# A change to a kernel

A Trainium2 kernel in Tile for eight cores. Each change is traced through the code before it is run; then its result is given, and at the end why.

## The inputs

From the reference program:

~~~python
kernel_name = 'mk_decoder_preln_d1_seqx_r4_672255'
~~~

The reference program's inputs, by name, type and shape, before any split over the cores:

~~~text
x: bfloat16 [32, 112, 256]
ctx_1024: bfloat16 [32, 375, 256]
L0_attn_W_qkv: bfloat16 [256, 768]
L0_attn_W_out: bfloat16 [256, 256]
L0_xattn_Wq: bfloat16 [256, 256]
L0_xattn_Wkv: bfloat16 [256, 512]
L0_xattn_Wo: bfloat16 [256, 256]
L0_xattn_rel_bias: bfloat16 [32, 16]
L0_ffn_router_w: bfloat16 [8, 256]
L0_ffn_gate_w: bfloat16 [8, 256, 512]
L0_ffn_gate_b: bfloat16 [8, 512]
L0_ffn_up_w: bfloat16 [8, 256, 512]
L0_ffn_up_b: bfloat16 [8, 512]
L0_ffn_down_w: bfloat16 [8, 512, 256]
L0_ffn_down_b: bfloat16 [8, 256]
~~~

## The kernel

This version passes the check below.

~~~python
import numpy as np
import ml_dtypes
import concourse.bass as bass
from concourse import mybir
BF = mybir.dt.bfloat16
F32 = mybir.dt.float32
AF = mybir.ActivationFunctionType
OP = mybir.AluOpType
AX = mybir.AxisListType
PSUM = bass.MemoryType.PSUM
B, S, D, KC, H = 4, 112, 256, 375, 16
T = B * S
CH = [(0, 128), (128, 128), (256, 119)]
RUNS = [[15, 0], [14, 21], [13, 48], [12, 66], [11, 80], [10, 89], [9, 96], [8, 100], [7, 104], [6, 105], [5, 106],
        [4, 107], [3, 108], [2, 109], [1, 110], [0, 111], [17, 112], [18, 113], [19, 114], [20, 115], [21, 116],
        [22, 117], [23, 118], [24, 119], [25, 123], [26, 127], [27, 134], [28, 143], [29, 157], [30, 175], [31, 202]]
NF = 512
NWARM = 8
RC_LO, RC_HI = 1e-25, 1e20
MULC = (0, 1, 2)
ORDER = [8 * g + 2 * r + p for r in range(4) for g in range(2) for p in range(2)]
def input_shard_spec():
    sh = (("core_a", "core_b", "hbm"), None, None)
    return {"x": sh, "ctx_1024": sh}
def _table(parts):
    off, o = {}, 0
    for n, a in parts.items():
        off[n] = (o, a.shape[1])
        o += a.shape[1]
    return np.concatenate(list(parts.values()), 1).astype(ml_dtypes.bfloat16), off
def _consts():
    c = {}
    c["ident"] = np.eye(128, dtype=np.float32)
    j = np.zeros((128, 112), np.float32)
    j[np.arange(112), 111 - np.arange(112)] = 1
    c["rev"] = j
    k = np.arange(128)[:, None]
    q = np.arange(112)[None, :]
    c["cmask"] = np.where((k <= q) & (k > q - 64), 0.0, -1e30).astype(np.float32)
    d = {}
    oh = np.zeros((32, NF), np.float32)
    for n, (bk, i0) in enumerate(RUNS):
        i1 = RUNS[n + 1][1] if n + 1 < len(RUNS) else NF
        oh[bk, i0:i1] = 1
    d["oh"] = oh
    return _table(c), _table(d)
def kernel(tc, ins, outs):
    nc = tc.nc
    (cb_np, off), (db_np, off2) = _consts()
    cdram = nc.inline_tensor(cb_np, name="cbtab")
    ddram = nc.inline_tensor(db_np, name="dbtab")
    fscr = [nc.dram_tensor(f"fscr{i}", [H, NF], BF) for i in range(2)]
    x, ctx = ins["x"], ins["ctx_1024"]
    V, A, G, PE = nc.vector, nc.scalar, nc.gpsimd, nc.tensor
    with tc.tile_pool(name="per", bufs=1) as per, tc.tile_pool(name="wk", bufs=3) as wk:
        x_sb = per.tile([S, B, D], BF, name="x_sb")
        nc.sync.dma_start(out=x_sb[:], in_=x.rearrange("b s d -> s b d"))
        relb = per.tile([32, H], BF, name="relb")
        nc.scalar.dma_start(out=relb[:], in_=ins["L0_xattn_rel_bias"][:, :])
        cb2 = per.tile([32, db_np.shape[1]], BF, name="cb2")
        nc.scalar.dma_start(out=cb2[:], in_=ddram[:, :])
        cb = per.tile([128, cb_np.shape[1]], BF, name="cb")
        nc.scalar.dma_start(out=cb[:], in_=cdram[:, :])
        wqkv = per.tile([128, 2, 768], BF, name="wqkv")
        nc.sync.dma_start(out=wqkv[:], in_=ins["L0_attn_W_qkv"].rearrange("(k p) n -> p k n", p=128))
        A.preload_act_table_set("natural_log_exp_and_others")
        ctx_sb = per.tile([128, 12, D], BF, name="ctx_sb")
        cf = ctx.rearrange("b k d -> (b k) d")
        nc.sync.dma_start(out=ctx_sb[:, 0:4, :], in_=cf[0:512, :].rearrange("(c p) d -> p c d", p=128))
        wkv = per.tile([128, 2, 512], BF, name="wkv")
        nc.sync.dma_start(out=wkv[:], in_=ins["L0_xattn_Wkv"].rearrange("(k p) n -> p k n", p=128))
        w256 = {}
        for n in ["L0_xattn_Wq", "L0_attn_W_out", "L0_xattn_Wo"]:
            w256[n] = per.tile([128, 2, 256], BF, name=n)
            nc.sync.dma_start(out=w256[n][:], in_=ins[n].rearrange("(k p) n -> p k n", p=128))
        nc.sync.dma_start(out=ctx_sb[:, 4:8, :], in_=cf[512:1024, :].rearrange("(c p) d -> p c d", p=128))
        nc.sync.dma_start(out=ctx_sb[:, 8:11, :], in_=cf[1024:1408, :].rearrange("(c p) d -> p c d", p=128))
        nc.sync.dma_start(out=ctx_sb[:92, 11, :], in_=cf[1408:1500, :])
        rw = per.tile([8, D], BF, name="rw")
        nc.sync.dma_start(out=rw[:], in_=ins["L0_ffn_router_w"][:, :])
        gbr = per.tile([64, 128], BF, name="gbr")
        nc.sync.dma_start(out=gbr[:32, :], in_=ins["L0_ffn_gate_b"].rearrange("e (c p) -> (e c) p", p=128))
        nc.sync.dma_start(out=gbr[32:, :], in_=ins["L0_ffn_up_b"].rearrange("e (c p) -> (e c) p", p=128))
        db = per.tile([8, D], BF, name="db")
        nc.sync.dma_start(out=db[:], in_=ins["L0_ffn_down_b"][:, :])
        wg = per.tile([128, 8, 2, 512], BF, name="wg")
        wu = per.tile([128, 8, 2, 512], BF, name="wu")
        wd = per.tile([128, 8, 4, 256], BF, name="wd")
        def C(n, p=128):
            o, w = off[n]
            return cb[:p, o:o + w]
        def C2(n, p=32):
            o, w = off2[n]
            return cb2[:p, o:o + w]
        ident, rev, cm0 = C("ident"), C("rev", 112), C("cmask", S)
        warm = per.tile([128, 512], BF, name="warm")
        V.memset(warm[:], 0.0)
        rcall = per.tile([S, 8, H], F32, name="rcall")
        ones = per.tile([S, S], BF, name="ones")
        G.memset(ones[:], 1.0)
        ysb = {0: per.tile([S, 2 * D + 16], BF, name="y0"), 2: per.tile([S, 2 * D], BF, name="y2")}
        every = {0: per.tile([S, 8, 2 * D + 16], BF, name="every0"), 2: per.tile([S, 8, 2 * D], BF, name="every2")}
        G.memset(ysb[0][:, 2 * D:], 0.0)
        eps = per.tile([128, 1], F32, name="eps")
        V.memset(eps[:], 1e-5)
        identf = per.tile([112, 112], F32, name="identf")
        va = per.tile([S, B, H, 17], BF, name="va")
        vx = per.tile([128, B, 3, H, 17], BF, name="vx")
        ctxT = per.tile([128, 2, 1536], BF, name="ctxT")
        kxT = per.tile([128, 2, 1536], BF, name="kxT")
        G.memset(va[:, :, :, 16:17], 1.0)
        G.memset(vx[:, :, :, :, 16:17], 1.0)
        G.memset(ctxT[:, :, 1500:], 0.0)
        NP = 5
        Pbuf = [per.tile([128, H * S + 16], BF, name=f"P{i}") for i in range(NP)]
        for p in Pbuf:
            G.memset(p[:, H * S:], 0.0)
        pcount = [0]
        EBm = per.tile([128, 3, H, S], BF, name="EBm")
        x2 = per.tile([S, B, D], F32, name="x2")
        x3 = per.tile([S, B, D], F32, name="x3")
        wqm = per.tile([128, 2, 2, 256], BF, name="wqm")
        wxm = per.tile([128, 2, 2, 256], BF, name="wxm")
        G.memset(wqm[:], 0.0)
        G.memset(wxm[:], 0.0)
        q2 = per.tile([128, 2, B, 2, S], BF, name="q2")
        kT = per.tile([128, 2, T], BF, name="kT")
        xnT = per.tile([128, 2, T], BF, name="xnT")
        xn3T = per.tile([128, 2, T], BF, name="xn3T")
        rwT = per.tile([128, 2, 8], F32, name="rwT")
        gub = per.tile([128, 64], F32, name="gub")
        gates = per.tile([S, B, 8], F32, name="gates")
        gT = per.tile([8, B, 128], BF, name="gT")
        G.memset(gT[:], 0.0)
        def newton_rsqrt(dst, var, tag, n):
            vv = wk.tile([S, n], F32, name="nv" + tag)
            t1 = wk.tile([S, n], F32, name="nt" + tag)
            I32 = mybir.dt.int32
            V.tensor_scalar(out=vv[:], in0=var, scalar1=1e-5, scalar2=None, op0=OP.add)
            V.tensor_scalar(out=t1[:].bitcast(I32), in0=vv[:].bitcast(I32), scalar1=1, scalar2=None, op0=OP.logical_shift_right)
            V.tensor_scalar(out=dst.bitcast(I32), in0=t1[:].bitcast(I32), scalar1=-1, scalar2=0x5F3759DF, op0=OP.mult, op1=OP.add)
            for _ in range(3):
                V.tensor_tensor(out=t1[:], in0=dst, in1=dst, op=OP.mult)
                V.scalar_tensor_tensor(out=t1[:], in0=t1[:], scalar=-0.5, in1=vv[:], op0=OP.mult, op1=OP.mult)
                V.scalar_tensor_tensor(out=dst, in0=t1[:], scalar=1.5, in1=dst, op0=OP.add, op1=OP.mult)
        E = mybir.EngineType
        from contextlib import ExitStack
        with ExitStack() as es:
            pM = es.enter_context(tc.tile_pool(name="pM", bufs=2, space=PSUM))
            pO = es.enter_context(tc.tile_pool(name="pO", bufs=2, space=PSUM))
            es2 = ExitStack()
            pS = es2.enter_context(tc.tile_pool(name="pS", bufs=2, space=PSUM))
            def misc(shape, dt):
                return pM.tile(shape, dt, name="misc")
            evi = [0]
            def evac(out, in_, eng=None):
                if eng is None:
                    eng = "AV"[evi[0] % 2]
                    evi[0] += 1
                (A.copy if eng == "A" else V.tensor_copy)(out=out, in_=in_)
            for i in range(2 * NWARM):
                wt = pS.tile([128, 2, 512], F32, name="Sp")
                wr = warm[:] if i < NWARM else x_sb[:, 0:2].rearrange("p b d -> p (b d)")
                PE.matmul(wt[:, 0, :], lhsT=wr[:, 0:128], rhs=wr, start=True, stop=True)
            relp = per.tile([32, 4, 2, 2], BF, name="relp")
            V.tensor_copy(out=relp[:], in_=relb[:].rearrange("b (g r p) -> b r g p", g=2, r=4, p=2))
            ft = misc([H, NF], F32)
            PE.matmul(ft[:], lhsT=relp[:].rearrange("b r g p -> b (r g p)"), rhs=C2("oh"), start=True, stop=True)
            fsb = per.tile([H, 2, NF], BF, name="fsb")
            A.copy(out=fsb[:, 0], in_=ft[:])
            A.activation(out=fsb[:, 1], in_=ft[:], func=AF.Exp)
            for i in range(2):
                nc.sync.dma_start(out=fscr[i][:, :], in_=fsb[:, i])
            for c, (o, n) in enumerate(CH):
                nc.sync.dma_start(out=EBm[:n, c], in_=bass.AP(tensor=fscr[int(c in MULC)], offset=o, ap=[[1, n], [NF, H], [1, S]]))
            for e in range(8):
                nc.sync.dma_start(out=wg[:, e], in_=ins["L0_ffn_gate_w"][e].rearrange("(k p) f -> p k f", p=128))
                nc.sync.dma_start(out=wu[:, e], in_=ins["L0_ffn_up_w"][e].rearrange("(k p) f -> p k f", p=128))
                nc.sync.dma_start(out=wd[:, e], in_=ins["L0_ffn_down_w"][e].rearrange("(k p) f -> p k f", p=128))
            st1 = per.tile([S, B, 6], F32, name="st1")
            mv1 = per.tile([S, B, 2], F32, name="mv1")
            rs1 = per.tile([S, B], F32, name="rs1")
            for b in range(B):
                V.bn_stats(out=st1[:, b], in_=x_sb[:, b])
            for b in range(B):
                V.bn_aggr(out=mv1[:, b], in_=st1[:, b])
            A.activation(out=rs1[:], in_=mv1[:, :, 1], func=AF.Ln, bias=eps[:S, :], scale=1.0)
            A.activation(out=rs1[:], in_=rs1[:], func=AF.Exp, scale=-0.5)
            xn1 = per.tile([S, B, D], BF, name="xn1")
            for bb in range(2):
                tp = misc([128, 2, 2, S], BF)
                for i in range(2):
                    b = 2 * bb + i
                    xn = xn1[:, b]
                    V.tensor_scalar(out=xn, in0=x_sb[:, b], scalar1=mv1[:, b, 0:1], scalar2=rs1[:, b:b + 1], op0=OP.subtract, op1=OP.mult)
                    for k in range(2):
                        PE.transpose(tp[:, k, i, :], xn[:, 128 * k:128 * k + 128], ident[:S, :S])
                evac(xnT[:, :, 2 * bb * S:2 * (bb + 1) * S], tp[:].rearrange("p k i s -> p k (i s)"))
            for k in range(2):
                for par in range(2):
                    eng = V if k == 0 else G
                    eng.tensor_copy(out=wqm[:, par, k].rearrange("p (h j d) -> p h j d", j=2, d=16)[:, :, par],
                                    in_=wqkv[:, k, 0:256].rearrange("p (h j d) -> p h j d", j=2, d=16)[:, :, par])
                    G.tensor_copy(out=wxm[:, par, k].rearrange("p (h j d) -> p h j d", j=2, d=16)[:, :, par],
                                  in_=w256["L0_xattn_Wq"][:, k].rearrange("p (h j d) -> p h j d", j=2, d=16)[:, :, par])
            def qkv_q(g, par):
                ps = (pO.tile([128, 512], F32, name="O") if par else misc([128, 512], F32))
                for k in range(2):
                    PE.matmul(ps[:, :T], lhsT=wqm[:, par, k, 128 * g:128 * g + 128], rhs=xnT[:, k, :], start=k == 0, stop=k == 1)
                evac(q2[:, g, :, par, :], ps[:, :T].rearrange("p (b s) -> p b s", b=B))
            def qkv_k(g):
                ps = misc([128, 512], F32)
                for k in range(2):
                    PE.matmul(ps[:, :T], lhsT=wqkv[:, k, 256 + 128 * g:384 + 128 * g], rhs=xnT[:, k, :], start=k == 0, stop=k == 1)
                evac(kT[:, g, :], ps[:, :T])
            def qkv_v(bb):
                ps = misc([S, 2, D], F32)
                for i in range(2):
                    b = 2 * bb + i
                    for k in range(2):
                        PE.matmul(ps[:, i], lhsT=xnT[:, k, b * S:(b + 1) * S], rhs=wqkv[:, k, 512:], start=k == 0, stop=k == 1)
                evac(va[:, 2 * bb:2 * bb + 2, :, 0:16], ps[:].rearrange("p i (h d) -> p i h d", h=H))
            for g in range(2):
                for par in range(2):
                    qkv_q(g, par)
                qkv_k(g)
            def ctx_tr(i4):
                tp = misc([128, 2, 4, 128], BF)
                for j in range(4):
                    i = 4 * i4 + j
                    n = 128 if i < 11 else 92
                    for k in range(2):
                        PE.transpose(tp[:, k, j, :n], ctx_sb[:n, i, 128 * k:128 * k + 128], ident[:n, :n])
                w = 512 if i4 < 2 else 476
                evac(ctxT[:, :, 512 * i4:512 * i4 + w], tp[:].rearrange("p k j s -> p k (j s)")[:, :, :w], "V")
            def ctx_k(i, g):
                o = 512 * i
                ps = misc([128, 512], F32)
                for k in range(2):
                    PE.matmul(ps[:], lhsT=wkv[:, k, 128 * g:128 * g + 128], rhs=ctxT[:, k, o:o + 512], start=k == 0, stop=k == 1)
                evac(kxT[:, g, o:o + 512], ps[:], "A")
            vxf = vx[:].rearrange("p b c h d -> p (b c) h d")
            def ctx_v(j):
                ps = misc([128, 2, D], F32)
                for ii in range(2):
                    b, c = divmod(2 * j + ii, 3)
                    o = b * KC + CH[c][0]
                    for k in range(2):
                        PE.matmul(ps[:, ii], lhsT=ctxT[:, k, o:o + 128], rhs=wkv[:, k, 256:], start=k == 0, stop=k == 1)
                evac(vxf[:, 2 * j:2 * j + 2, :, 0:16], ps[:].rearrange("p i (h d) -> p i h d", h=H), "A")
            def ctx_gen():
                for i in range(3):
                    ctx_tr(i)
                    yield
                    for g in range(2):
                        ctx_k(i, g)
                        yield
                    for j in ((0,), (1, 2), (3, 4, 5))[i]:
                        ctx_v(j)
                        yield
            def bias_gen():
                V.tensor_copy(out=identf[:], in_=ident[:112, :112])
                tb = misc([128, 2, 8], BF)
                for k in range(2):
                    PE.transpose(tb[:, k, :], rw[:, 128 * k:128 * k + 128], ident[:8, :8])
                V.tensor_copy(out=rwT[:], in_=tb[:])
                yield
                tb = misc([128, 64], BF)
                PE.transpose(tb[:], gbr[:], ident[:64, :64])
                V.tensor_copy(out=gub[:], in_=tb[:])
                yield
            def transp(src, dst, perm, eng):
                tp = misc([128, 2, S], BF)
                for k in range(2):
                    PE.transpose(tp[:, k, :], src[:, 128 * k:128 * k + 128], perm)
                evac(dst, tp[:], eng)
            def normalise(O, idx):
                On = wk.tile([S, D], BF, name="On")
                rc = rcall[:, idx]
                V.reciprocal(out=rc, in_=O[:S, :, 16])
                V.tensor_tensor(out=On[:].rearrange("p (h d) -> p h d", h=H), in0=O[:S, :, 0:16],
                                in1=rc.unsqueeze(2).to_broadcast([S, H, 16]), op=OP.mult)
                return On
            def outproj(OT, w, res, dst):
                ps = misc([S, D], F32)
                for k in range(2):
                    PE.matmul(ps[:], lhsT=OT[:, k, :], rhs=w256[w][:, k, :], start=k == 0, stop=k == 1)
                V.tensor_tensor(out=dst, in0=ps[:], in1=res, op=OP.add)
            def stats(src, tag):
                st = wk.tile([S, 6], F32, name="st" + tag)
                mv = wk.tile([S, 2], F32, name="mv" + tag)
                V.bn_stats(out=st[:], in_=src)
                V.bn_aggr(out=mv[:], in_=st[:])
                return mv
            qxs = [per.tile([128, 2, 2, S], BF, name=f"qx{b}") for b in range(B)]
            def chain_S(b, O, On=None):
                On = On or normalise(O, b)
                yield
                OT = wk.tile([128, 2, S], BF, name="OT")
                transp(On, OT[:], ident[:S, :S], "V")
                yield
                outproj(OT, "L0_attn_W_out", x_sb[:, b], x2[:, b])
                mv = stats(x2[:, b], "2")
                rs = wk.tile([S, 1], F32, name="rs2")
                A.activation(out=rs[:], in_=mv[:, 1:2], func=AF.Ln, bias=eps[:S, :], scale=1.0)
                A.activation(out=rs[:], in_=rs[:], func=AF.Exp, scale=-0.5)
                yield
                xn = wk.tile([S, D], BF, name="xn")
                V.tensor_scalar(out=xn[:], in0=x2[:, b], scalar1=mv[:, 0:1], scalar2=rs[:, 0:1], op0=OP.subtract, op1=OP.mult)
                yield
                xnT2 = wk.tile([128, 2, S], BF, name="xnT2")
                transp(xn, xnT2[:], rev, "V")
                yield
                ps = misc([128, 2, 2, S], F32)
                for g in range(2):
                    for par in range(2):
                        for k in range(2):
                            PE.matmul(ps[:, g, par], lhsT=wxm[:, par, k, 128 * g:128 * g + 128], rhs=xnT2[:, k, :], start=k == 0, stop=k == 1)
                evac(qxs[b][:], ps[:], "V")
                yield
            def chain_X(b, O, On=None):
                On = On or normalise(O, 4 + b)
                yield
                OT = wk.tile([128, 2, S], BF, name="OT")
                transp(On, OT[:], rev, "V")
                yield
                outproj(OT, "L0_xattn_Wo", x2[:, b], x3[:, b])
                mv = stats(x3[:, b], "3")
                yield
                rs = wk.tile([S, 1], F32, name="rs3")
                if b < 2:
                    A.activation(out=rs[:], in_=mv[:, 1:2], func=AF.Ln, bias=eps[:S, :], scale=1.0)
                    A.activation(out=rs[:], in_=rs[:], func=AF.Exp, scale=-0.5)
                else:
                    newton_rsqrt(rs[:], mv[:, 1:2], "3", 1)
                xf = wk.tile([S, D], F32, name="xf")
                V.tensor_scalar(out=xf[:], in0=x3[:, b], scalar1=mv[:, 0:1], scalar2=rs[:, 0:1], op0=OP.subtract, op1=OP.mult)
                yield
                tp = misc([128, 2, S], F32)
                for k in range(2):
                    PE.transpose(tp[:, k, :], xf[:, 128 * k:128 * k + 128], identf[:])
                xfT = wk.tile([128, 2, S], F32, name="xfT", bufs=4)
                evac(xfT[:], tp[:], "A")
                G.tensor_copy(out=xn3T[:, :, b * S:(b + 1) * S], in_=xfT[:])
                yield
                if b < 2 or not fast[0]:
                    yield from route(b, xfT)
                else:
                    routes.append(route(b, xfT))
            def route(b, xfT):
                lg = misc([S, 8], F32)
                for k in range(2):
                    PE.matmul(lg[:], lhsT=xfT[:, k, :], rhs=rwT[:, k, :], start=k == 0, stop=k == 1)
                m8 = wk.tile([S, 8], F32, name="m8")
                V.max(out=m8[:], in_=lg[:])
                lgs = wk.tile([S, 8], F32, name="lgs")
                V.tensor_scalar(out=lgs[:], in0=lg[:], scalar1=m8[:, 0:1], scalar2=None, op0=OP.subtract)
                mk = wk.tile([S, 8], F32, name="mk")
                V.tensor_scalar(out=mk[:], in0=lg[:], scalar1=m8[:, 1:2], scalar2=None, op0=OP.is_ge)
                ex = wk.tile([S, 8], F32, name="ex")
                zs = wk.tile([S, 1], F32, name="zs")
                if b < 2:
                    A.activation(out=ex[:], in_=lgs[:], func=AF.Exp, accum_out=zs[:])
                    yield
                else:
                    th = wk.tile([S, 8], F32, name="th")
                    dn = wk.tile([S, 8], F32, name="dn")
                    A.activation(out=th[:], in_=lgs[:], func=AF.Tanh, scale=0.5)
                    yield
                    V.tensor_scalar(out=dn[:], in0=th[:], scalar1=-1.0, scalar2=1.0, op0=OP.mult, op1=OP.add)
                    V.reciprocal(out=dn[:], in_=dn[:])
                    V.scalar_tensor_tensor(out=ex[:], in0=th[:], scalar=1.0, in1=dn[:], op0=OP.add, op1=OP.mult)
                    V.tensor_reduce(out=zs[:], in_=ex[:], axis=AX.X, op=OP.add)
                em = wk.tile([S, 8], F32, name="em")
                V.tensor_tensor(out=em[:], in0=mk[:], in1=ex[:], op=OP.mult)
                sm = wk.tile([S, 1], F32, name="sm")
                V.tensor_reduce(out=sm[:], in_=em[:], axis=AX.X, op=OP.add)
                V.scalar_tensor_tensor(out=sm[:], in0=zs[:], scalar=1e-9, in1=sm[:], op0=OP.mult, op1=OP.add)
                V.reciprocal(out=sm[:], in_=sm[:])
                V.tensor_scalar(out=gates[:, b], in0=em[:], scalar1=sm[:, 0:1], scalar2=None, op0=OP.mult)
                yield
                gp = misc([8, S], F32)
                PE.transpose(gp[:], gates[:, b], identf[:])
                V.tensor_copy(out=gT[:, b, :S], in_=gp[:])
                yield
            units = [("S", b, 0) for b in range(B)] + [("X", b, c) for b in range(B) for c in range(3)]
            Ps, Os, Sps = {}, {}, {}
            def score(hs):
                kind, b, c = units[hs // 2]
                t = hs % 2
                Sp = pS.tile([128, 2, 512], F32, name="Sp")
                Sps[hs] = Sp
                n = S if kind == "S" else CH[c][1]
                addb = kind == "S" or c not in MULC
                if addb:
                    for rr in range(2):
                        bb = cm0.unsqueeze(1).to_broadcast([S, 4, S]) if kind == "S" else EBm[:n, c, 8 * t + 4 * rr:8 * t + 4 * rr + 4]
                        PE.matmul(Sp[:, rr, :448].rearrange("p (h s) -> p h s", h=4), lhsT=ident[:n, :], rhs=bb, start=True, stop=False, skip_group_check=True)
                for g in range(2):
                    for rr in range(2):
                        r = 2 * t + rr
                        if kind == "S":
                            kk = kT[32 * r:32 * r + 32, g, b * S:(b + 1) * S]
                            qq = q2[32 * r:32 * r + 32, g, b]
                        else:
                            o = b * KC + CH[c][0]
                            kk = kxT[32 * r:32 * r + 32, g, o:o + n]
                            qq = qxs[b][32 * r:32 * r + 32, g]
                        PE.matmul(Sp[:n, rr, 224 * g:224 * g + 224], lhsT=kk, rhs=qq.rearrange("p j s -> p (j s)"),
                                  start=not addb, stop=True, skip_group_check=True)
            def expo(hs):
                kind, b, c = units[hs // 2]
                t = hs % 2
                n = S if kind == "S" else CH[c][1]
                if t == 0:
                    Ps[hs // 2] = Pbuf[pcount[0] % NP]
                    pcount[0] += 1
                P = Ps[hs // 2]
                A.activation(out=P[:n, t * 896:(t + 1) * 896].rearrange("p (a c) -> p a c", a=2),
                             in_=Sps[hs][:n, :, :448], func=AF.Exp, scale=0.25 if kind == "S" else 1.0)
            def mult(hs):
                kind, b, c = units[hs // 2]
                if kind == "S" or c not in MULC:
                    return
                t = hs % 2
                n = CH[c][1]
                P = Ps[hs // 2]
                (G if c == 0 else V).tensor_tensor(out=P[:n, t * 896:(t + 1) * 896].rearrange("p (h s) -> p h s", h=8),
                                                       in0=P[:n, t * 896:(t + 1) * 896].rearrange("p (h s) -> p h s", h=8),
                                                       in1=EBm[:n, c, 8 * t:8 * t + 8], op=OP.mult)
            avn = {}
            def av(hs):
                kind, b, c = units[hs // 2]
                t = hs % 2
                key = (kind, b)
                if key not in Os:
                    Os[key] = pO.tile([128, H, 17], F32, name="O")
                    avn[key] = 0
                tot = 2 if kind == "S" else 6
                O, P = Os[key], Ps[hs // 2]
                n = S if kind == "S" else CH[c][1]
                for pos in range(8 * t, 8 * t + 8):
                    h = ORDER[pos]
                    vv = va[:, b, h, :] if kind == "S" else vx[:n, b, c, h, :]
                    PE.matmul(O[:, h, :], lhsT=P[:n, pos * S:pos * S + 128], rhs=vv, start=avn[key] == 0 and pos == 8 * t,
                              stop=avn[key] == tot - 1, skip_group_check=True)
                avn[key] += 1
                if avn[key] == tot:
                    chains.append(chain_S(b, O) if kind == "S" else chain_X(b, O))
                    owner[id(chains[-1])] = key
            chains, owner, routes, fast = [], {}, [], [True]
            done = set()
            def advance(lst, k=99):
                for gen in list(lst)[:k]:
                    try:
                        next(gen)
                    except StopIteration:
                        lst.remove(gen)
                        done.add(owner.get(id(gen)))
            bg = [bias_gen()]
            qkv_v(0)
            cx = [ctx_gen()]
            vdone = [False]
            pend_mult, pend_av = [], []
            NH = 2 * len(units)
            score(0)
            hs = 0
            step = 0
            scored = 1
            while hs < NH or pend_av or pend_mult:
                assert step < 200
                advance(chains)
                while scored <= hs + 1 and scored < NH:
                    kind, b, c = units[scored // 2]
                    if not (kind == "S" or ("S", b) in done):
                        break
                    score(scored)
                    scored += 1
                did = None
                if hs < scored and hs < NH:
                    expo(hs)
                    did = hs
                    hs += 1
                for h2 in pend_mult:
                    mult(h2)
                    k2 = units[h2 // 2]
                    pend_av.append((step + (4 if k2[0] == "X" and k2[2] == 0 else 1), h2))
                pend_mult = [did] if did is not None else []
                for it in [p for p in pend_av if p[0] <= step]:
                    pend_av.remove(it)
                    av(it[1])
                if step == 0:
                    qkv_v(1)
                else:
                    advance(cx, 1)
                    advance(bg, 1)
                step += 1
            xchains = list(chains)
            es2.close()
            pG = es.enter_context(tc.tile_pool(name="pG", bufs=4, space=PSUM))
            def moe_group(b0, nb, side):
                t0, n = b0 * S, nb * S
                acc = wk.tile([S, 2, D], F32, name="acc", bufs=2)
                hbuf = {}
                def down(e):
                    h = hbuf.pop(e)
                    if e == 0:
                        Z = pO.tile([128, 2, D], F32, name="O")
                        for i in range(nb):
                            PE.matmul(Z[:, i, :], lhsT=gT[:, b0 + i, :], rhs=db[:], start=i == 0, stop=True, skip_group_check=True)
                        V.tensor_tensor(out=acc[:], in0=Z[:S], in1=x3[:, b0:b0 + nb], op=OP.add)
                    Y = pO.tile([128, 2, D], F32, name="O")
                    for i in range(nb):
                        for f in range(4):
                            PE.matmul(Y[:, i, :], lhsT=h[:, f, i * S:i * S + 128], rhs=wd[:, e, f, :], start=i == 0 and f == 0,
                                      stop=f == 3, skip_group_check=True)
                        dst = ysb[b0][:, i * D:(i + 1) * D] if e == 7 else acc[:, i]
                        V.scalar_tensor_tensor(out=dst, in0=Y[:S, i, :], scalar=gates[:, b0 + i, e:e + 1], in1=acc[:, i], op0=OP.mult, op1=OP.add)
                for e in range(8):
                    h = wk.tile([128, 4, 224 + 16], BF, name="h", bufs=3)
                    sl = wk.tile([128, 4, n], BF, name="sl", bufs=2)
                    G.memset(h[:, :, n:n + 16], 0.0)
                    for f in range(4):
                        gu = pG.tile([128, 2, 256], F32, name="gu")
                        for j, w in enumerate((wg, wu)):
                            for k in range(2):
                                PE.matmul(gu[:, j, :n], lhsT=w[:, e, k, 128 * f:128 * f + 128], rhs=xn3T[:, k, t0:t0 + n],
                                          start=k == 0, stop=k == 1)
                        A.activation(out=sl[:, f, :], in_=gu[:, 0, :n], func=AF.Silu, bias=gub[:, 4 * e + f:4 * e + f + 1])
                        V.scalar_tensor_tensor(out=h[:, f, :n], in0=gu[:, 1, :n], scalar=gub[:, 32 + 4 * e + f:33 + 4 * e + f],
                                               in1=sl[:, f, :], op0=OP.add, op1=OP.mult)
                        if f % 2 == 0:
                            continue
                        advance(side)
                    hbuf[e] = h
                    if e:
                        down(e - 1)
                down(7)
                if fast[0] and b0 == 0:
                    while side:
                        advance(side)
                    flag()
                send(b0, nb)
            def flag():
                ok = wk.tile([S, 8, H], F32, name="ok")
                okr = wk.tile([S, 1], F32, name="okr")
                okb = wk.tile([S, 1], BF, name="okb")
                V.tensor_scalar(out=ok[:], in0=rcall[:], scalar1=RC_LO, scalar2=None, op0=OP.is_ge)
                V.scalar_tensor_tensor(out=ok[:], in0=rcall[:], scalar=RC_HI, in1=ok[:], op0=OP.is_le, op1=OP.mult)
                V.tensor_reduce(out=okr[:], in_=ok[:], axis=AX.XY, op=OP.min)
                V.tensor_copy(out=okb[:], in_=okr[:])
                rk = wk.tile([32, H], F32, name="rk")
                rkr = wk.tile([32, 1], F32, name="rkr")
                rkb = wk.tile([32, 1], BF, name="rkb")
                V.tensor_scalar(out=rk[:], in0=relb[:], scalar1=-20.0, scalar2=None, op0=OP.is_ge)
                V.scalar_tensor_tensor(out=rk[:], in0=relb[:], scalar=20.0, in1=rk[:], op0=OP.is_le, op1=OP.mult)
                V.tensor_reduce(out=rkr[:], in_=rk[:], axis=AX.X, op=OP.min)
                V.tensor_copy(out=rkb[:], in_=rkr[:])
                ps = misc([S, 1], F32)
                PE.matmul(ps[:], lhsT=ones[:], rhs=okb[:], start=True, stop=False)
                PE.matmul(ps[:], lhsT=ones[:32, :], rhs=rkb[:], start=False, stop=True)
                V.tensor_scalar(out=ysb[0][:, 2 * D:2 * D + 1], in0=ps[:], scalar1=S + 32 - 0.5, scalar2=None, op0=OP.is_lt)
            o = outs[0].rearrange("(r b) s d -> s r b d", r=8)
            def send(b0, nb):
                ev, y_sb = every[b0], ysb[b0]
                with tc.collective(replica_groups=[list(range(8))], shared_outs=[ev[:]], sems=1) as cc:
                    (recv,) = cc.sems
                    cc.remote_dma_broadcast_einops(ev[:], y_sb[:], remote_sem=recv, repeat="R p f -> S p R f")
                    cc.wait_inc(recv, 16, acquire=[ev[:]])
                for i in range(nb):
                    (nc.scalar if i and b0 else nc.sync).dma_start(out=o[:, :, b0 + i, :], in_=ev[:, :, i * D:(i + 1) * D])
            def moe_pass(side):
                moe_group(0, 2, side)
                while side:
                    advance(side)
                moe_group(2, 2, [])
            while xchains:
                advance(xchains)
            moe_pass(routes)
            fast[0] = False
            fl = per.tile([1, 1], F32, name="fl")
            fli = per.tile([1, 1], mybir.dt.int32, name="fli")
            V.tensor_reduce(out=fl[:], in_=every[0][0:1, :, 2 * D:2 * D + 1], axis=AX.XY, op=OP.max)
            V.tensor_copy(out=fli[:], in_=fl[:])
            bad = nc.values_load(fli[0:1, 0:1], min_val=0, max_val=1,
                                 skip_runtime_bounds_check_because="a maximum of 0/1 flags; selects a branch only")
        with tc.If(bad > 0), tc.tile_pool(name="sf", bufs=1) as sf, ExitStack() as es:
            pM = es.enter_context(tc.tile_pool(name="pM2", bufs=2, space=PSUM))
            pO = es.enter_context(tc.tile_pool(name="pO2", bufs=2, space=PSUM))
            pG = es.enter_context(tc.tile_pool(name="pG2", bufs=4, space=PSUM))
            def safe_attn(kind, b):
                O = pO.tile([128, H, 17], F32, name="O")
                On = wk.tile([S, D], BF, name="On")
                sm = wk.tile([S, H], F32, name="sfsm")
                scale, n = (0.25, S) if kind == "S" else (1.0, KC)
                chunks = [(0, S)] if kind == "S" else CH
                for pos, h in enumerate(ORDER):
                    g, r, p = h // 8, (h % 8) // 2, h % 2
                    rows = slice(32 * r, 32 * r + 32)
                    ps = misc([S, 512], F32)
                    if kind == "X" and pos % 8 == 0:
                        BQ = sf.tile([S, 8, KC], BF, name="BQ")
                        nc.sync.dma_start(out=BQ[:], in_=bass.AP(tensor=fscr[0], offset=pos * NF, ap=[[1, S], [NF, 8], [1, KC]]))
                    if kind == "S":
                        PE.matmul(ps[:, :n], lhsT=cm0, rhs=ident[:S, :S], start=True, stop=False, skip_group_check=True)
                        PE.matmul(ps[:, :n], lhsT=q2[rows, g, b, p, :], rhs=kT[rows, g, b * S:b * S + n], start=False, stop=True, skip_group_check=True)
                    else:
                        PE.matmul(ps[:, :n], lhsT=ident[:S, :S], rhs=BQ[:, pos % 8, :], start=True, stop=False, skip_group_check=True)
                        PE.matmul(ps[:, :n], lhsT=qxs[b][rows, g, p, :], rhs=kxT[rows, g, b * KC:b * KC + n], start=False, stop=True, skip_group_check=True)
                    mx = wk.tile([S, 1], F32, name="sfmx")
                    V.tensor_reduce(out=mx[:], in_=ps[:, :n], axis=AX.X, op=OP.max)
                    V.tensor_scalar(out=mx[:], in0=mx[:], scalar1=-scale, scalar2=None, op0=OP.mult)
                    Pq = sf.tile([S, KC], BF, name="Pq")
                    A.activation(out=Pq[:, :n], in_=ps[:, :n], func=AF.Exp, scale=scale, bias=mx[:, 0:1], accum_out=sm[:, h:h + 1])
                    for ci, (o0, w) in enumerate(chunks):
                        tp = misc([128, S], BF)
                        PE.transpose(tp[:w, :], Pq[:, o0:o0 + w], ident[:S, :S])
                        PT = wk.tile([128, S], BF, name="sfPT")
                        V.tensor_copy(out=PT[:w, :], in_=tp[:w, :])
                        vv = va[:, b, h, 0:16] if kind == "S" else vx[:w, b, ci, h, 0:16]
                        PE.matmul(O[:S, h, 0:16], lhsT=PT[:w, :], rhs=vv, start=pos == 0 and ci == 0, stop=ci == len(chunks) - 1, skip_group_check=True)
                rc = wk.tile([S, H], F32, name="sfrc")
                V.reciprocal(out=rc[:], in_=sm[:])
                V.tensor_tensor(out=On[:].rearrange("p (h d) -> p h d", h=H), in0=O[:S, :, 0:16],
                                in1=rc[:].unsqueeze(2).to_broadcast([S, H, 16]), op=OP.mult)
                return On
            for b in range(B):
                for _ in chain_S(b, None, safe_attn("S", b)):
                    pass
                for _ in chain_X(b, None, safe_attn("X", b)):
                    pass
            moe_pass([])
~~~

## The check

Each version is built for the chip and then run in the instruction-level simulator with its race detector on. The run must end, and the outputs must be finite and agree with the reference within bounds. A version can fail by a data race, a semaphore race, a deadlock, NaN or inf, wrong values, a read of memory that it has not written, or a refusal by the build. The simulator fills memory that was never written with NaN and refuses most reads of bytes that still belong to an earlier tile. Tile gives a tile its slot at its first write; tiles of one tag take their slots in the order in which the code first writes them, while other ready work may be reordered; a deadlock over slots is found when the kernel is built.

## Change 1, to the kernel above

~~~diff
--- before.py
+++ after.py
@@ -16,6 +16,7 @@
         [22, 117], [23, 118], [24, 119], [25, 123], [26, 127], [27, 134], [28, 143], [29, 157], [30, 175], [31, 202]]
 NF = 512
 NWARM = 8
+CAP = 96
 RC_LO, RC_HI = 1e-25, 1e20
 MULC = (0, 1, 2)
 ORDER = [8 * g + 2 * r + p for r in range(4) for g in range(2) for p in range(2)]
@@ -37,6 +38,10 @@
     k = np.arange(128)[:, None]
     q = np.arange(112)[None, :]
     c["cmask"] = np.where((k <= q) & (k > q - 64), 0.0, -1e30).astype(np.float32)
+    c["iota"] = np.tile(np.arange(1, CAP + 1, dtype=np.float32), (128, 1))
+    lt = np.zeros((128, 112), np.float32)
+    lt[:112] = np.arange(112)[:, None] < np.arange(112)[None, :]
+    c["lt"] = lt
     d = {}
     oh = np.zeros((32, NF), np.float32)
     for n, (bk, i0) in enumerate(RUNS):
@@ -130,19 +135,16 @@
         rwT = per.tile([128, 2, 8], F32, name="rwT")
         gub = per.tile([128, 64], F32, name="gub")
         gates = per.tile([S, B, 8], F32, name="gates")
+        mkall = per.tile([S, B, 8], BF, name="mkall")
+        p1all = per.tile([S, B, 8], BF, name="p1all")
+        xnb = per.tile([S, B, D], BF, name="xnb")
         gT = per.tile([8, B, 128], BF, name="gT")
         G.memset(gT[:], 0.0)
-        def newton_rsqrt(dst, var, tag, n):
-            vv = wk.tile([S, n], F32, name="nv" + tag)
-            t1 = wk.tile([S, n], F32, name="nt" + tag)
-            I32 = mybir.dt.int32
-            V.tensor_scalar(out=vv[:], in0=var, scalar1=1e-5, scalar2=None, op0=OP.add)
-            V.tensor_scalar(out=t1[:].bitcast(I32), in0=vv[:].bitcast(I32), scalar1=1, scalar2=None, op0=OP.logical_shift_right)
-            V.tensor_scalar(out=dst.bitcast(I32), in0=t1[:].bitcast(I32), scalar1=-1, scalar2=0x5F3759DF, op0=OP.mult, op1=OP.add)
-            for _ in range(3):
-                V.tensor_tensor(out=t1[:], in0=dst, in1=dst, op=OP.mult)
-                V.scalar_tensor_tensor(out=t1[:], in0=t1[:], scalar=-0.5, in1=vv[:], op0=OP.mult, op1=OP.mult)
-                V.scalar_tensor_tensor(out=dst, in0=t1[:], scalar=1.5, in1=dst, op0=OP.add, op1=OP.mult)
+        mhalf = per.tile([S, 1], F32, name="mhalf")
+        G.memset(mhalf[:], -0.5)
+        def pool_rsqrt(dst, var):
+            G.tensor_scalar(out=dst, in0=var, scalar1=1e-5, scalar2=None, op0=OP.add)
+            G.tensor_tensor(out=dst, in0=dst, in1=mhalf[:], op=OP.pow)
         E = mybir.EngineType
         from contextlib import ExitStack
         with ExitStack() as es:
@@ -332,7 +334,7 @@
                     A.activation(out=rs[:], in_=mv[:, 1:2], func=AF.Ln, bias=eps[:S, :], scale=1.0)
                     A.activation(out=rs[:], in_=rs[:], func=AF.Exp, scale=-0.5)
                 else:
-                    newton_rsqrt(rs[:], mv[:, 1:2], "3", 1)
+                    pool_rsqrt(rs[:], mv[:, 1:2])
                 xf = wk.tile([S, D], F32, name="xf")
                 V.tensor_scalar(out=xf[:], in0=x3[:, b], scalar1=mv[:, 0:1], scalar2=rs[:, 0:1], op0=OP.subtract, op1=OP.mult)
                 yield
@@ -342,11 +344,15 @@
                 xfT = wk.tile([128, 2, S], F32, name="xfT", bufs=4)
                 evac(xfT[:], tp[:], "A")
                 G.tensor_copy(out=xn3T[:, :, b * S:(b + 1) * S], in_=xfT[:])
+                G.tensor_copy(out=xnb[:, b], in_=xf[:])
                 yield
                 if b < 2 or not fast[0]:
                     yield from route(b, xfT)
                 else:
                     routes.append(route(b, xfT))
+            ohflat = ctx_sb[:].rearrange("p c d -> p (c d)")
+            def ohv(j):
+                return ohflat[:S, j * 16 * CAP:(j + 1) * 16 * CAP].rearrange("p (i e c) -> p i e c", i=2, e=8)
             def route(b, xfT):
                 lg = misc([S, 8], F32)
                 for k in range(2):
@@ -355,8 +361,16 @@
                 V.max(out=m8[:], in_=lg[:])
                 lgs = wk.tile([S, 8], F32, name="lgs")
                 V.tensor_scalar(out=lgs[:], in0=lg[:], scalar1=m8[:, 0:1], scalar2=None, op0=OP.subtract)
-                mk = wk.tile([S, 8], F32, name="mk")
-                V.tensor_scalar(out=mk[:], in0=lg[:], scalar1=m8[:, 1:2], scalar2=None, op0=OP.is_ge)
+                mk = mkall[:, b]
+                V.tensor_scalar(out=mk, in0=lg[:], scalar1=m8[:, 1:2], scalar2=None, op0=OP.is_ge)
+                if fast[0]:
+                    cp = misc([S, 8], F32)
+                    PE.matmul(cp[:], lhsT=C("lt", S), rhs=mk, start=True, stop=b % 2 == 0)
+                    if b % 2:
+                        PE.matmul(cp[:], lhsT=ones[:], rhs=mkall[:, b - 1], start=False, stop=True)
+                    V.scalar_tensor_tensor(out=p1all[:, b], in0=cp[:], scalar=1.0, in1=mk, op0=OP.add, op1=OP.mult)
+                    V.tensor_tensor(out=ohv(0)[:, b % 2], in0=C("iota", S).unsqueeze(1).to_broadcast([S, 8, CAP]),
+                                    in1=p1all[:, b].unsqueeze(2).to_broadcast([S, 8, CAP]), op=OP.is_equal)
                 ex = wk.tile([S, 8], F32, name="ex")
                 zs = wk.tile([S, 1], F32, name="zs")
                 if b < 2:
@@ -372,12 +386,15 @@
                     V.scalar_tensor_tensor(out=ex[:], in0=th[:], scalar=1.0, in1=dn[:], op0=OP.add, op1=OP.mult)
                     V.tensor_reduce(out=zs[:], in_=ex[:], axis=AX.X, op=OP.add)
                 em = wk.tile([S, 8], F32, name="em")
-                V.tensor_tensor(out=em[:], in0=mk[:], in1=ex[:], op=OP.mult)
+                V.tensor_tensor(out=em[:], in0=mk, in1=ex[:], op=OP.mult)
                 sm = wk.tile([S, 1], F32, name="sm")
                 V.tensor_reduce(out=sm[:], in_=em[:], axis=AX.X, op=OP.add)
                 V.scalar_tensor_tensor(out=sm[:], in0=zs[:], scalar=1e-9, in1=sm[:], op0=OP.mult, op1=OP.add)
                 V.reciprocal(out=sm[:], in_=sm[:])
                 V.tensor_scalar(out=gates[:, b], in0=em[:], scalar1=sm[:, 0:1], scalar2=None, op0=OP.mult)
+                if fast[0]:
+                    G.tensor_tensor(out=ohv(1)[:, b % 2], in0=ohv(0)[:, b % 2],
+                                    in1=gates[:, b].unsqueeze(2).to_broadcast([S, 8, CAP]), op=OP.mult)
                 yield
                 gp = misc([8, S], F32)
                 PE.transpose(gp[:], gates[:, b], identf[:])
@@ -498,9 +515,79 @@
             xchains = list(chains)
             es2.close()
             pG = es.enter_context(tc.tile_pool(name="pG", bufs=4, space=PSUM))
+            def moe_sparse(hf, side):
+                b0 = 2 * hf
+                oh, gg = ohv(0), ohv(1)
+                xg = ctxT[:, hf, 0:8 * CAP * 2].rearrange("p (k c) -> p k c", k=2)
+                oT = every[2][:].rearrange("p r f -> p (r f)") if hf == 0 else Pbuf[3][:]
+                half = 4 * CAP
+                for j in range(2):
+                    for k in range(2):
+                        xp = misc([128, half], F32)
+                        for i in range(2):
+                            PE.matmul(xp[:], lhsT=xnb[:, b0 + i, 128 * k:128 * k + 128],
+                                      rhs=oh[:, i, 4 * j:4 * j + 4].rearrange("p e c -> p (e c)"), start=i == 0, stop=i == 1)
+                        evac(xg[:, k, j * half:(j + 1) * half], xp[:])
+                Y = pO.tile([128, 2, D], F32, name="O")
+                def otrans(q):
+                    tp = misc([CAP, 4, 2, S], BF)
+                    for e4 in range(4):
+                        for i in range(2):
+                            PE.transpose(tp[:, e4, i, :], gg[:, i, 4 * q + e4, :], ident[:S, :S])
+                    evac(oT[:CAP, q * 8 * S:(q + 1) * 8 * S], tp[:].rearrange("p e i s -> p (e i s)"))
+                def scatter(p, eo):
+                    for i in range(2):
+                        for e2 in range(2):
+                            e = 2 * p + e2
+                            PE.matmul(Y[:, i, :], lhsT=oT[:CAP, (2 * e + i) * S:(2 * e + i) * S + 128], rhs=eo[:CAP, e2, :],
+                                      start=p == 0 and i == 0 and e2 == 0, stop=False, skip_group_check=True)
+                def down(p, hs2):
+                    ep = pO.tile([128, 2, D], F32, name="O")
+                    for e2 in range(2):
+                        e = 2 * p + e2
+                        for f in range(4):
+                            PE.matmul(ep[:, e2, :], lhsT=hs2[e2][:, f * CAP:f * CAP + 128], rhs=wd[:, e, f, :],
+                                      start=e2 == 0 and f == 0, stop=f == 3, skip_group_check=True)
+                    eo = wk.tile([128, 2, D], BF, name="eo", bufs=2)
+                    evac(eo[:CAP], ep[:CAP], "A" if p % 2 else "V")
+                    return eo
+                hp, pe = [], None
+                for e in range(8):
+                    h = wk.tile([128, 4 * CAP + 32], BF, name="hsp", bufs=4)
+                    sl = wk.tile([128, 4, CAP], BF, name="slsp")
+                    G.memset(h[:, 4 * CAP:], 0.0)
+                    for f in range(4):
+                        gu = pG.tile([128, 2, 256], F32, name="gu")
+                        for j, w in enumerate((wg, wu)):
+                            for k in range(2):
+                                PE.matmul(gu[:, j, :CAP], lhsT=w[:, e, k, 128 * f:128 * f + 128], rhs=xg[:, k, e * CAP:(e + 1) * CAP],
+                                          start=k == 0, stop=k == 1)
+                        A.activation(out=sl[:, f, :], in_=gu[:, 0, :CAP], func=AF.Silu, bias=gub[:, 4 * e + f:4 * e + f + 1])
+                        V.scalar_tensor_tensor(out=h[:, f * CAP:(f + 1) * CAP], in0=gu[:, 1, :CAP],
+                                               scalar=gub[:, 32 + 4 * e + f:33 + 4 * e + f], in1=sl[:, f, :], op0=OP.add, op1=OP.mult)
+                    advance(side)
+                    if e in (0, 2):
+                        otrans(e // 2)
+                    hp.append(h)
+                    if e % 2 == 0 and e:
+                        eo = down(e // 2 - 1, hp[e - 2:e])
+                        if pe is not None:
+                            scatter(*pe)
+                        pe = (e // 2 - 1, eo)
+                eo = down(3, hp[6:8])
+                scatter(*pe)
+                while hf == 0 and side:
+                    advance(side)
+                for i in range(2):
+                    PE.matmul(Y[:, i, :], lhsT=gT[:, b0 + i, :], rhs=db[:], start=False, stop=False, skip_group_check=True)
+                scatter(3, eo)
+                V.tensor_tensor(out=ysb[b0][:, 0:2 * D].rearrange("p (b d) -> p b d", b=2), in0=Y[:S], in1=x3[:, b0:b0 + 2], op=OP.add)
+                if hf == 0:
+                    flag()
+                send(b0, 2)
             def moe_group(b0, nb, side):
                 t0, n = b0 * S, nb * S
-                acc = wk.tile([S, 2, D], F32, name="acc", bufs=2)
+                acc = wk.tile([S, 2, D], F32, name="acc", bufs=1)
                 hbuf = {}
                 def down(e):
                     h = hbuf.pop(e)
@@ -517,8 +604,8 @@
                         dst = ysb[b0][:, i * D:(i + 1) * D] if e == 7 else acc[:, i]
                         V.scalar_tensor_tensor(out=dst, in0=Y[:S, i, :], scalar=gates[:, b0 + i, e:e + 1], in1=acc[:, i], op0=OP.mult, op1=OP.add)
                 for e in range(8):
-                    h = wk.tile([128, 4, 224 + 16], BF, name="h", bufs=3)
-                    sl = wk.tile([128, 4, n], BF, name="sl", bufs=2)
+                    h = wk.tile([128, 4, 224 + 16], BF, name="h", bufs=1)
+                    sl = wk.tile([128, 4, n], BF, name="sl", bufs=1)
                     G.memset(h[:, :, n:n + 16], 0.0)
                     for f in range(4):
                         gu = pG.tile([128, 2, 256], F32, name="gu")
@@ -536,10 +623,6 @@
                     if e:
                         down(e - 1)
                 down(7)
-                if fast[0] and b0 == 0:
-                    while side:
-                        advance(side)
-                    flag()
                 send(b0, nb)
             def flag():
                 ok = wk.tile([S, 8, H], F32, name="ok")
@@ -548,7 +631,8 @@
                 V.tensor_scalar(out=ok[:], in0=rcall[:], scalar1=RC_LO, scalar2=None, op0=OP.is_ge)
                 V.scalar_tensor_tensor(out=ok[:], in0=rcall[:], scalar=RC_HI, in1=ok[:], op0=OP.is_le, op1=OP.mult)
                 V.tensor_reduce(out=okr[:], in_=ok[:], axis=AX.XY, op=OP.min)
-                V.tensor_copy(out=okb[:], in_=okr[:])
+                V.tensor_reduce(out=okb[:], in_=p1all[:], axis=AX.XY, op=OP.max)
+                V.scalar_tensor_tensor(out=okb[:], in0=okb[:], scalar=float(CAP), in1=okr[:], op0=OP.is_le, op1=OP.mult)
                 rk = wk.tile([32, H], F32, name="rk")
                 rkr = wk.tile([32, 1], F32, name="rkr")
                 rkb = wk.tile([32, 1], BF, name="rkb")
@@ -570,6 +654,10 @@
                 for i in range(nb):
                     (nc.scalar if i and b0 else nc.sync).dma_start(out=o[:, :, b0 + i, :], in_=ev[:, :, i * D:(i + 1) * D])
             def moe_pass(side):
+                if fast[0]:
+                    moe_sparse(0, side)
+                    moe_sparse(1, [])
+                    return
                 moe_group(0, 2, side)
                 while side:
                     advance(side)
@@ -599,8 +687,8 @@
                     rows = slice(32 * r, 32 * r + 32)
                     ps = misc([S, 512], F32)
                     if kind == "X" and pos % 8 == 0:
-                        BQ = sf.tile([S, 8, KC], BF, name="BQ")
-                        nc.sync.dma_start(out=BQ[:], in_=bass.AP(tensor=fscr[0], offset=pos * NF, ap=[[1, S], [NF, 8], [1, KC]]))
+                        BQ = ohflat[:S, 0:8 * KC].rearrange("p (h k) -> p h k", h=8)
+                        nc.sync.dma_start(out=BQ, in_=bass.AP(tensor=fscr[0], offset=pos * NF, ap=[[1, S], [NF, 8], [1, KC]]))
                     if kind == "S":
                         PE.matmul(ps[:, :n], lhsT=cm0, rhs=ident[:S, :S], start=True, stop=False, skip_group_check=True)
                         PE.matmul(ps[:, :n], lhsT=q2[rows, g, b, p, :], rhs=kT[rows, g, b * S:b * S + n], start=False, stop=True, skip_group_check=True)
~~~

### Trace

1. The diff, hunk by hunk.
 - `CAP = 96`; table `cb` gains `iota` (96 columns) and `lt` (112 columns).
 - New `per` tiles `mkall`, `p1all`, `xnb`, `mhalf`; `newton_rsqrt` becomes `pool_rsqrt` on GpSimd.
 - `chain_X` writes `xnb`. `ohv(j)` views `ctx_sb` as two [112, 2, 8, 96] arrays.
 - `route` writes `mkall`, `p1all`, `ohv(0)`, `ohv(1)` and takes a second `misc` tile, `cp`.
 - `moe_sparse` is new. It uses `ctxT` as `xg`, `every[2]` or `Pbuf[3]` as `oT`, tag "O" for `Y` and `ep`, and tags `hsp`, `slsp`, `eo`.
 - `moe_group` gets fewer bufs and loses its flag block; `flag` tests `p1all`; `moe_pass` branches; `BQ` moves into `ctx_sb`.

2. Tables: `cb` is 128 + 112 + 112 + 96 + 112 = 560 columns, and its tile takes its width from `cb_np.shape[1]`. `C("lt", S)` is [112, 112]. Values up to 96 are exact in bf16. Closed.

3. Space: `xnb` adds 2048 bytes, `cb` 416, and the small tiles about 130. In `wk`, `h`, `sl` and `acc` fall by 3840, 1792 and 2048 bytes, while `hsp`, `slsp` and `eo` add 3328, 2304 and 2048, so the two sides are equal. `BQ` gives back 6000 bytes. Total SBUF use does not grow.

4. `pool_rsqrt`: `G.tensor_scalar` and `G.tensor_tensor` read `mv`, `dst` and `mhalf`, all in SBUF, so the PSUM ban on GpSimd is respected. `mhalf` is set before use. The Trainium skill does not say whether `pow` is legal there; nothing printed refuses it.

5. Does `ohv` overwrite `ctx_sb` before `ctx_tr` has read it? `ctx_gen` takes one stage per step from step 1: four stages for i=0, five for i=1, so `ctx_tr(2)` is traced at step 10. `expo` for X of b=0 covers hs 8 to 13, so `chain_X(0)` begins later, and `route(0)` later still. Tile orders the write after the reads. The size is 2·1536 = 3072 = 12·256.

6. `route`, first part: `lg` and `cp` hold the two `misc` slots, and every read of `lg` comes before `cp`. `lt` counts strictly earlier tokens, `ones` adds the whole of batch b-1, and `p1all` is rank + 1 where selected and 0 elsewhere, so it matches `iota` 1..96. 224 is exact in bf16. `flag` compares the maximum with 96. Closed.

7. Gather: `xp` is [128, 384] fp32, 1536 bytes, within one bank. `xg` has 2·768 = 1536 columns of `ctxT[:, hf]`. `xnb` and all of `ohv(0)` are written before. Closed.

8. Slots of "O" in one `moe_sparse`: first writes run ep0, ep1, Y (scatter(0) at e=4), ep2, ep3. Y takes ep0's freed slot, and ep2 and ep3 follow in ep1's, since slots come from a free pool. Can ep3 wait on Y? No: ep2 is released by its `evac`. `hsp` with four bufs has h0 and h1 freed by `down(0)` at e=2, before h4. No cycle.

9. `down`: `hs2[e2][:, f * CAP:f * CAP + 128]` at f=3 reads columns 288..415, and `h` has 384 + 32 = 416, with the tail zeroed by `G.memset(h[:, 4 * CAP:], 0.0)`. Closed by that line.

10. `scatter`: `lhsT=oT[:CAP, (2 * e + i) * S:(2 * e + i) * S + 128]`. `otrans(q)` writes columns q·896 to q·896 + 895, so both calls write 0..1791. First trip, e=0, i=0: columns 0..127, written. Middle, e=3, i=1: columns 784..911, used by scatter(1) at e=6, after `otrans(1)` at e=2; written. Last, e=7, i=1: start 1680, columns 1680..1807. Who writes 1792..1807?

11. For hf=1, `oT` is `Pbuf[3]`, whose columns 1792..1807 are zeroed by `G.memset(p[:, H * S:], 0.0)`. For hf=0, `oT` is `every[2]` flattened, [112, 4096]. No memset covers `every`; its only other writer is the broadcast in `send(2, 2)`, which comes after `moe_sparse(1)`. `per` opens first with bufs=1, so those bytes have no earlier writer. The matmul of `scatter(3, eo)` at hf=0 therefore reads 16 columns that nothing wrote. The simulator holds NaN there.

12. Is the read harmless because only `Y[:S]` is consumed? Those columns feed Y partitions 112..127, which no line copies out, so the output need not become NaN through them. The read itself still happens on every schedule and puts NaN into PSUM. `Pbuf`, `gT` and `h` have their equivalent tails cleared explicitly.

13. The reuse of `ohv(1)` by the second half. `routes` holds `route(2)` and `route(3)`, and `moe_sparse(0, side)` calls `advance(side)` once per expert. At e=0 both run to their first yield, overwriting `ohv(0)`; the gather was traced earlier, so that is safe. `otrans(0)` then reads `gg` for experts 0..3, still batches 0 and 1. At e=1 the second stage runs `G.tensor_tensor(out=ohv(1)[:, b % 2], ...)` with b = 2 and 3. At e=2 `otrans(1)` reads `gg[:, i, 4 * q + e4, :]`, experts 4..7.

14. Does any line order `otrans(1)` ahead of that write? Tile keeps the traced order of conflicting accesses, and the write is traced first. Experts 4..7 of the first half are thus scattered with the slots and gates of batches 2 and 3. This gives finite wrong numbers in rows of batches 0 and 1.

15. Remaining places. Peers writing `every[2]` while `oT` is still being read would have to get past the collective's ready signals, which Tile issues. `flag()` is called after `side` has drained, so `p1all` is complete for all four batches. `BQ` in `ctx_sb` is 3000 of 3072 columns. In the safe branch `fast[0]` is False, so `ohv` is not touched.

16. Weighing: two faults are certain on every schedule. The unwritten columns 1792..1807 are met during execution in `scatter(3)` of the first half. The overwritten `gg` shows only when outputs are compared. The forecast is a failure on reading memory never written, with the NaN on the way as its symptom and wrong values behind it should the padding rows be tolerated.

Verdict before the run: it reads memory that it has not written, or goes out of bounds (chance of passing: 4 in 100).

### Result

The version read memory that it had not written, or went out of bounds.

~~~text
concourse.bass_interp.WorkerFailure: Worker process crashed during simulation: 1 (exit code 1), 2 (exit code 1), 3 (exit code 1), 4 (exit code 1), 5 (exit code 1), 6 (exit code 1), 7 (exit code 1), 8 (exit code 1)
Worker 1 raised RuntimeError: Attempt to read data for sbuf tensor every2_142 (id: 28) accessed memory that's partially uninitialized
(The other workers' errors are in this exception's `raised`, and on stderr.)
~~~

## Trying a fix

Steps 10 and 11: `every2` in the message is `oT` at hf=0, columns 1792..1807. Steps 13 and 14 hold too: `otrans(1)` reads an overwritten `gg`. The repair must zero those columns and trace both `otrans` calls before the second `advance(side)`.

~~~diff
--- before.py
+++ after.py
@@ -107,4 +107,5 @@
         every = {0: per.tile([S, 8, 2 * D + 16], BF, name="every0"), 2: per.tile([S, 8, 2 * D], BF, name="every2")}
         G.memset(ysb[0][:, 2 * D:], 0.0)
+        G.memset(every[2][:, 3, D:D + 16], 0.0)
         eps = per.tile([128, 1], F32, name="eps")
         V.memset(eps[:], 1e-5)
@@ -566,7 +567,7 @@
                         V.scalar_tensor_tensor(out=h[:, f * CAP:(f + 1) * CAP], in0=gu[:, 1, :CAP],
                                                scalar=gub[:, 32 + 4 * e + f:33 + 4 * e + f], in1=sl[:, f, :], op0=OP.add, op1=OP.mult)
+                    if e < 2:
+                        otrans(e)
                     advance(side)
-                    if e in (0, 2):
-                        otrans(e // 2)
                     hp.append(h)
                     if e % 2 == 0 and e:
~~~

Flat column 1792 is 3·512 + 256, so the memset covers exactly the 16 missing columns. `otrans(0)` and `otrans(1)` now precede the `ohv(1)` write at e=1, and every `scatter` still follows. No space is added and the order of tag "O" is unchanged. The remaining risks are the last matmuls of `Y`, which have `stop=False`, and the bf16 rounding of gates and expert outputs. Both seem moderate, so a pass is likely. Chance of passing: 84 in 100.

The patched version passed the check.

The run confirms that with these two hunks the check passes; it does not test either alone, and the patched version was not run on a chip. The memset cures the unwritten read for the check. By the code, moving `otrans(1)` adds the order that the overwrite of `gg` calls for, and gives up having the transposes of experts 4 to 7 traced at e=2. Moving `otrans(0)` was not needed, since the first `advance(side)` does not write `ohv(1)`. Both steps of the change's design, gather and scatter, stay.

## Why change 1 failed

The deciding rule, that a matmul's read of unwritten bytes is refused, comes from the message and the stated check. Before the change no matmul read `every[2]`: the broadcast filled it and only the output DMAs read it. On the chip side, the tail columns feed only Y partitions 112 to 127, and `Y[:S]` reads 0 to 111, so by that code a chip's outputs would not be harmed by this fault (not run).

The moved `otrans` calls answer a separate fault of wrong values. Its rule is Tile's traced order: a read traced after an overwrite gets the new data.

On a chip. Only the checker objects to this; by the code and the pages no harm to the result on a chip follows (not run).

The trace in hindsight. The forecast was right. Step 10 decided it by asking for the writer of the tail, and step 11 found none. Step 11 misplaces `send(2, 2)`: it is the last call inside `moe_sparse(1)`, not after it, which is still later than the first half's `scatter(3, eo)`.

Step 12 is false in "puts NaN into PSUM", and step 16 in "the NaN on the way as its symptom": the run ended in a RuntimeError that refused the read, with no NaN reported.

Steps 13 and 14 hold in the code, but no run showed their wrong values. The pass settles step 4's `pow` for build and simulator only. Step 15's ready signals rest on code not printed.

To carry over. When a buffer is reused as scratch for an operand read in windows wider than their stride, as here 128 columns at a stride of 112, compute the last window's end and find the writer of its tail in each buffer the code may choose. Where generators refill a shared scratch array between loop trips, also check that all readers of its old contents are traced before the refill.
